# A change to a kernel

A Trainium2 kernel in raw Bass. Each change is traced through the code before it is run; then its result is given, and at the end why.

## The inputs

From the reference program:

~~~python
kernel_name = 'mk_perceiver_d1_seqx_r4_7ed362'
~~~

The reference program's inputs, by name, type and shape:

~~~text
x: float32 [1, 256, 512]
ctx_2048: float32 [1, 4096, 512]
mask_BxSx4224_bf0: bool [1, 256, 1056]
L0_xattn_wq: float32 [512, 512]
L0_xattn_wk: float32 [512, 512]
L0_xattn_wv: float32 [512, 512]
L0_xattn_wo: float32 [512, 512]
L0_attn_Wqa: float32 [512, 192]
L0_attn_g_qa: float32 [192]
L0_attn_Wqb: float32 [192, 3072]
L0_attn_Wkva: float32 [512, 192]
L0_attn_g_kva: float32 [128]
L0_attn_Wkvb: float32 [128, 4096]
L0_attn_Wo: float32 [2048, 512]
L0_ffn_router_w: float32 [512, 32]
L0_ffn_router_bias: float32 [32]
L0_ffn_w_gate: float32 [32, 512, 256]
L0_ffn_w_up: float32 [32, 512, 256]
L0_ffn_w_down: float32 [32, 256, 512]
L0_ffn_sw_gate: float32 [512, 512]
L0_ffn_sw_up: float32 [512, 512]
L0_ffn_sw_down: float32 [512, 512]
~~~

## The kernel

This version passes the check below. Parts that the changes do not touch are left out, as marked.

~~~python
from contextlib import ExitStack
import numpy as np
import concourse.bass as bass
from concourse import mybir
F32 = mybir.dt.float32
F32R = mybir.dt.float32r
ALU = mybir.AluOpType
ACT = mybir.ActivationFunctionType
AX = mybir.AxisListType.X
P = 128
T = 256
D = 512
NC = D // P
CTX = 4096
NG = CTX // 512
KEYS = CTX + T
HEADS, NOPE, ROPE, VDIM = 16, 128, 64, 128
Q_RANK, KV_RANK = 192, 128
QR2 = Q_RANK // 2
PAIRS = HEADS // 2
E, GROUPS, TOP_GROUPS, TOP, I = 32, 8, 4, 8, 256
PER = E // GROUPS
SHARED = 2
NE = E + SHARED
ROUTED_SCALE = 2.5
LN_EPS, RMS_EPS = 1e-5, 1e-6
XSCALE = 1.0 / float(np.sqrt(D))
MSCALE = float(NOPE + ROPE) ** -0.5
MASKED = -1e30
TAKEN = -3e38
T_WQ, T_WK, T_CT, T_WV, T_CN, T_WO, T_QKV, T_M = 0, 1, 2, 10, 11, 19, 20, 21
T_E = T_M + PAIRS
OFF = (0, 1280, 2304)
SLOT = 3072
X_SIZES = (1024, 1024)
Q_SIZES = (768, 768)
M_SIZES = (1024, 1024)
E_SIZES = (1280, 1024, 768)
C_ID, C_MASK, C_COS, C_SIN, C_RW, C_BIAS, C_GQ, C_GKV, C_TIE = 0, 128, 384, 640, 896, 1024, 1088, 1280, 1408
C_END = C_TIE + 2 * GROUPS * GROUPS
F01 = dict(ln1=1, s_even=2, s_new=6, pt_even=7, ot=11, ln2=12, rope=13, y=14, ln3=15, h_t=16, moe=16)
F23 = dict(q=1, s_odd=2, pt_new=6, pt_odd=7, ot=11, qkv=12, rope=13, scores=14, pt=15, ln3=30, moe=30)
F45 = dict(ln1=1, k=2, v=3, wo=4, ln2=5, c=6)
F4 = dict(q=7, o_last=15, rows=16, moe=17)
F5 = dict(k0=7, k=6, o=9, o_last=22, rows=23, moe=24)
F67 = dict(pv=1, c=2, rows=11)
F6 = dict(v=3, router=12, moe=13)
F7 = dict(rope_t=3, score=12, moe=13)
V_LN1, V_Q, V_K, V_V, V_PT, V_OT, V_LN2, V_C, V_M0 = 1, 5, 7, 9, 11, 29, 33, 37, 41
V_MLA = V_M0 + 4
PER_PAIR = 7
V_LN3 = V_MLA + (PAIRS - 1) * PER_PAIR + 4
V_H = V_LN3 + 4
class Tile:
    def __init__(self, j, s):
        self.slot = s % 2
        self.loaded = (j + (s // 2 + 1)) * 16
        self.number = j * 2 + s
    def split(self, k):
        return self.number + 1 if k < 2 else self.number + (1 - T_E)
    def free(self, k):
        return self.number - 1 if k < 2 else self.number + (-1 - T_E)
def perceiver_layer(nc, x, small, wq, wk, wv, wo, ctx_t, ctx_n, w_qkv, w_rope, w_mla, w_exp, out):
    with ExitStack() as ctx:
        def sb(name, shape, dt=F32):
            return ctx.enter_context(nc.sbuf_tensor(name, shape, dt))
        def sem(name):
            return ctx.enter_context(nc.semaphore(name))
        bank = [ctx.enter_context(nc.psum_tensor(f"bank{b}", [P, 512], F32)) for b in range(8)]
# ... lines 70 to 72 left out
        smalls = sb("smalls", [P, C_END])
# ... lines 74 to 89 left out
        sums = sb("sums", [P, 2, NG + 1])
# ... lines 91 to 101 left out
        operands = sb("operands", [P, 11776], F32R)
        def op(at, *shape):
            v = operands[:, at:at + int(np.prod(shape))]
            names = "abc"[:len(shape)]
            if len(shape) == 1:
                return v
            return v.rearrange(f"p ({' '.join(names)}) -> p {' '.join(names)}",
                               **dict(zip(names[1:], shape[1:])))
        q_hi, q_lo = op(0, NC, T), op(1024, NC, T)
        k_hi, k_lo = op(2048, NC, T), op(3072, NC, T)
        v_hi, v_lo = op(4096, 2, D), op(5120, 2, D)
        pt_hi, pt_lo = op(6144, 2, 2, 512), op(8192, 2, 2, 512)
        ot_hi, ot_lo = op(0, NC, T), op(1024, NC, T)
        qc_hi, qc_lo = op(2048, 2, T), op(2560, 2, T)
        ckr_hi, ckr_lo = op(3072, 3, T), op(3840, 3, T)
        kvc_hi, kvc_lo = ckr_hi[:, 0, :], ckr_lo[:, 0, :]
        kr_hi, kr_lo = ckr_hi[:, 1:3, :], ckr_lo[:, 1:3, :]
        mq_hi, mq_lo = op(4608, 2, T), op(5120, 2, T)
        mk_hi, mk_lo = op(5632, 2, T), op(6144, 2, T)
        qr_hi, qr_lo = op(6656, T), op(6912, T)
        mv_hi, mv_lo = op(7168, 2, 2, T), op(8192, 2, 2, T)
        mpt_hi, mpt_lo = op(9216, 2, 384), op(9984, 2, 384)
        mo_hi, mo_lo = op(10752, 2, T), op(11264, 2, T)
        h_hi, h_lo = op(0, 2, 512), op(1024, 2, 512)
        scores = sb("scores", [P, 2, KEYS])
        def row(at, n):
            return scores[:, 0, at:at + n]
        squares = row(1664, 320)
        qkv_row = row(2176, 768).rearrange("p (h n) -> p h n", h=2)
        qc_row = row(1024, 384).rearrange("p (h n) -> p h n", h=2)
        kvc_row = row(1408, 256).rearrange("p (h n) -> p h n", h=2)
        kr_cos, kr_sin = row(256, ROPE), row(320, ROPE)
        kr_row = row(384, 512).rearrange("p (h n) -> p h n", h=2)
        pair_probs = row(2176, 768).rearrange("p (h n) -> p h n", h=2)
        last_probs = row(2176, 256), row(2432, 512)
        last_pt_hi, last_pt_lo = (op(9216, 256), op(9472, 512)), (op(9984, 256), op(10240, 512))
        q_raw = scores[:, 1, 0:2048].rearrange("p (h n) -> p h n", h=2)
        q_cos = scores[:, 1, 2048:2304].rearrange("p (h n) -> p h n", h=2)
        q_sin = scores[:, 1, 2304:2560].rearrange("p (h n) -> p h n", h=2)
# ... lines 141 to 144 left out
        def route(at, n):
            return scores[:, 1, 2048 + at:2048 + at + n]
# ... lines 147 to 154 left out
        bank_full = [sem(f"bank_full{b}") for b in range(8)]
# ... lines 156 to 164 left out
        s_copied = sem("s_copied")
        s_max = sem("s_max")
        bias_ready = sem("bias_ready")
        p_ready = sem("p_ready")
        o_ready = sem("o_ready")
        res_done = sem("res_done")
        kr_zeroed = sem("kr_zeroed")
        kr_part = sem("kr_part")
        kr_done = sem("kr_done")
        rows_ready = sem("rows_ready")
        m_max_ready = sem("m_max_ready")
        m_bias_ready = sem("m_bias_ready")
        m_exp = sem("m_exp")
        m_inv_ready = sem("m_inv_ready")
        m_norm = sem("m_norm")
        rope_w_loaded = sem("rope_w_loaded")
# ... lines 181 to 186 left out
        rope_part = sem("rope_part")
# ... lines 188 to 194 left out
        stored = sem("stored")
        def split_hi(act, t, k, sizes, first=False):
            act.wait_ge((loaded_b if k else loaded_a)[t.slot], t.loaded)
            if not first:
                act.wait_ge(used[k], t.free(k))
            at, n = OFF[k], sizes[k]
            act.copy(w_hi[:, t.slot, at:at + n], raw[:, t.slot, at:at + n]).then_inc(hi_split[k], 1)
        def split_lo(eng, t, k, sizes):
            eng.wait_ge(hi_split[k], t.split(k))
            at, n = OFF[k], sizes[k]
            eng.tensor_tensor(w_lo[:, t.slot, at:at + n], raw[:, t.slot, at:at + n],
                              w_hi[:, t.slot, at:at + n].bitcast(F32), ALU.subtract) \
               .then_inc(lo_split[k], 1)
        def out_hi(act, b, full, hi, n, rows=slice(0, P), at=0, scale=1.0):
            act.wait_ge(bank_full[b], full)
            act.activation(hi, bank[b][rows, at:at + n], ACT.Copy, scale=scale).then_inc(ev_hi, 1)
        def out_lo(dve, b, number, hi, lo, n, rows=slice(0, P), at=0):
            dve.wait_ge(ev_hi, number)
            dve.tensor_tensor(lo, bank[b][rows, at:at + n], hi.bitcast(F32), ALU.subtract) \
               .then_inc(ev_lo, 1)
        def flat(v):
            return v.rearrange("p a b -> p (a b)")
        def half(h):
            return slice(h * P, h * P + P)
        def chunks(v, b, h, rows, at, n):
            return v[rows, at:at + n, half(h)], bank[b][rows, 0:n * P].rearrange("p (c n) -> p c n", c=n)
        def half_hi(act, b, full, hi, h, n, rows=slice(0, P), at=0):
            act.wait_ge(bank_full[b], full)
            to, result = chunks(hi, b, h, rows, at, n)
            act.activation(to, result, ACT.Copy).then_inc(ev_hi, 1)
        def half_lo(dve, b, number, hi, lo, h, n, rows=slice(0, P), at=0):
            dve.wait_ge(ev_hi, number)
            to, result = chunks(lo, b, h, rows, at, n)
            dve.tensor_tensor(to, result, hi[rows, at:at + n, half(h)].bitcast(F32), ALU.subtract) \
               .then_inc(ev_lo, 1)
        def tokens_hi(act, b, full, hi, h):
            for k in range(2):
                half_hi(act, b + k, full, hi, h, 2, at=2 * k)
        def tokens_lo(dve, b, number, hi, lo, h):
            for k in range(2):
                half_lo(dve, b + k, number + k, hi, lo, h, 2, at=2 * k)
        def turn_queries(eng, pair, parts):
            at = pair * P
            cos, sin = (smalls[:, c:c + 2 * P].rearrange("p (h n) -> p h n", h=2) for c in (C_COS, C_SIN))
            eng.tensor_tensor(q_cos, q_raw[:, :, at:at + P], cos, ALU.mult).then_inc(rope_part, 1)
            for a in range(2):
                to, other = a * ROPE, at + (1 - a) * ROPE
                eng.tensor_tensor(q_sin[:, :, to:to + ROPE], q_raw[:, :, other:other + ROPE],
                                  sin[:, :, to:to + ROPE], ALU.mult).then_inc(rope_part, 1)
            eng.wait_ge(rope_part, parts + 3)
            eng.tensor_tensor(q_rope, q_cos, q_sin, ALU.add).then_inc(rope_ready, 1)
        block = ctx.enter_context(nc.Block())
        @block.sync
        def _(sp):
            def load(t, src, sizes, first=False):
                for part, k, at, n in ((loaded_a, 0, 0, sizes[0]), (loaded_b, 1, sizes[0], sum(sizes[1:]))):
                    if not first:
                        sp.wait_ge(lo_split[k], t.free(k))
                    sp.dma_start(raw[:, t.slot, OFF[k]:OFF[k] + n], src[:, at:at + n]).then_inc(part[t.slot], 16)
            for h in range(2):
                sp.dma_start(res[:, h, :], x[:, h, :]).then_inc(x_loaded[h], 16)
            sp.dma_start(smalls[:, C_ID:C_MASK], small[:, C_ID:C_MASK]).then_inc(ident_loaded, 16)
            load(Tile(0, T_WQ), wq, X_SIZES, first=True)
            sp.dma_start(smalls[:, C_MASK:C_END], small[:, C_MASK:C_END]).then_inc(small_loaded, 16)
            load(Tile(0, T_WK), wk, X_SIZES, first=True)
            sp.dma_start(probs[0:QR2].rearrange("p a b c -> p (a b c)"), w_rope[0:QR2, :]).then_inc(rope_w_loaded, 16)
            with sp.Fori(0, NG // 2) as j:
                for s in range(2):
# ... lines 263 to 282 left out
        def _(pe):
            ident = smalls[:, C_ID:C_ID + P]
            def product(o, a, b, start, stop, told=None):
                ins = pe.matmul(o, a[0], b[0], start=start, stop=False)
                if told is not None:
                    ins.then_inc(told, 1)
                pe.matmul(o, a[0], b[1], start=False, stop=False)
                return pe.matmul(o, a[1], b[0], start=False, stop=stop)
            def ready(t, k):
                pe.wait_ge(lo_split[k], t.split(k))
            def wcols(t, at, n, rows=P):
                return w_hi[0:rows, t.slot, at:at + n], w_lo[0:rows, t.slot, at:at + n]
            def x_chunk(t, c, at=0, n=512):
                return wcols(t, OFF[c // 2] + (c % 2) * 512 + at, n)
            def transpose_half(src, h, b, ready_sem, count, told=None):
                pe.wait_ge(ready_sem, count)
                for c in range(NC):
                    ins = pe.transpose(bank[b + c // 2][:, (c % 2) * P:(c % 2) * P + P],
                                       src[:, h, c * P:c * P + P], ident)
                    if told is not None and c == 0:
                        ins.then_inc(told, 1)
                    if c % 2:
                        ins.then_inc(bank_full[b + c // 2], 1)
# ... lines 306 to 370 left out
            def transpose_probs(ring, exps, blocks=4, told=None):
                for h in range(2):
                    pe.wait_ge(p_ready, exps + (h + 1))
                    for k in range(blocks):
                        ins = pe.transpose(bank[2 * ring + h][:, k * P:k * P + P],
                                           probs[:, ring, h, k * P:k * P + P], ident)
                        if told is not None and h == k == 0:
                            ins.then_inc(told, 1)
                    ins.then_inc(bank_full[2 * ring + h], 1)
# ... lines 380 to 414 left out
            def transpose_q(h):
                pe.wait_ge(qc_ready, h + 1)
                for c in range(2):
                    ins = pe.transpose(bank[4 + 2 * h][0:QR2, c * P:c * P + P],
                                       qc_row[:, h, c * QR2:c * QR2 + QR2], ident)
                ins.then_inc(bank_full[4 + 2 * h], 1)
            def transpose_kv(h):
                pe.wait_ge(rows_ready, h + 1)
                pe.transpose(bank[5 + 2 * h][:, 0:P], kvc_row[:, h, :], ident)
                for d in range(2):
                    ins = pe.transpose(bank[5 + 2 * h][:, (d + 1) * P:(d + 2) * P],
                                       kr_row[:, h, d * P:d * P + P], ident)
                ins.then_inc(bank_full[5 + 2 * h], 1)
            def qkv_half(h, midway):
                t = Tile(0, T_QKV)
                for c in range(NC):
                    if c % 2 == 0:
                        pe.wait_ge(ev_lo, V_LN2 + 2 * h + c // 2)
                    if h == 0 and c % 2 == 0:
                        ready(t, c // 2)
                    ins = product(bank[2 + h][:, 0:384], (xt_hi[:, c, half(h)], xt_lo[:, c, half(h)]),
                                  wcols(t, OFF[c // 2] + (c % 2) * 384, 384), c == 0, c == NC - 1)
                    if h == 1 and c == 1:
                        ins.then_inc(used[0], 1)
                    if c == 1:
                        midway()
                ins.then_inc(bank_full[2 + h], 1)
# ... lines 442 to 455 left out
            pe.wait_ge(rope_w_lo, 2)
            pe.wait_ge(ev_lo, V_C)
            rope_queries(0, midway=lambda: transpose_q(1), told=used[1])
            transpose_kv(0)
            pe.wait_ge(ev_lo, V_C + 1)
            rope_queries(1, midway=lambda: transpose_kv(1))
            def project_pair(t, out_split):
# ... lines 463 to 477 left out
            def rope_transpose(rope, told=None):
                pe.wait_ge(rope_ready, rope)
                for h in range(2):
                    ins = pe.transpose(bank[7][:, half(h)], q_rope[:, h, :], ident)
                    if told is not None and h == 0:
                        ins.then_inc(told, 1)
                ins.then_inc(bank_full[7], 1)
            def score_pair(told=None):
                for hd in range(2):
                    for h, at, n in ((1, 0, T), (0, T, P)):
                        o = bank[2 + hd][:, at:at + n]
                        product(o, (mq_hi[:, hd, half(h)], mq_lo[:, hd, half(h)]),
                                (mk_hi[:, hd, 0:n], mk_lo[:, hd, 0:n]), True, False,
                                told if hd == 0 and h == 1 else None)
                        ins = product(o, (qr_hi[:, half(h)], qr_lo[:, half(h)]),
                                      (kr_hi[:, hd, 0:n], kr_lo[:, hd, 0:n]), False, True)
                    ins.then_inc(bank_full[2 + hd], 1)
            def transpose_pair(normed, told=None):
                for hd in range(2):
                    pe.wait_ge(m_norm, normed + 2 * (hd + 1))
                    for dst, src in ((0, T), (P, 0), (T, P)):
                        ins = pe.transpose(bank[2 + hd][:, dst:dst + P], pair_probs[:, hd, src:src + P], ident)
                        if told is not None and hd == dst == 0:
                            ins.then_inc(told, 1)
                    ins.then_inc(bank_full[2 + hd], 1)
            def values_pair(ring, number):
                for hd in range(2):
                    pe.wait_ge(ev_lo, number + hd)
                    a = slice(hd * VDIM, hd * VDIM + VDIM)
                    product(bank[5][:, hd * T:hd * T + T], (mv_hi[:, ring, 0, a], mv_lo[:, ring, 0, a]),
                            (mpt_hi[:, hd, 0:T], mpt_lo[:, hd, 0:T]), True, False)
                    ins = product(bank[5][:, hd * T + P:hd * T + T], (mv_hi[:, ring, 1, a], mv_lo[:, ring, 1, a]),
                                  (mpt_hi[:, hd, T:T + P], mpt_lo[:, hd, T:T + P]), False, True)
                ins.then_inc(bank_full[5], 1)
            def out_pair(t, first=False, last=False, halves=(0, 1)):
                ready(t, 1)
                for h in halves:
                    for hd in range(2):
                        ins = product(bank[h][:, :], (mo_hi[:, hd, half(h)], mo_lo[:, hd, half(h)]),
                                      wcols(t, OFF[1] + hd * 512, 512), first and hd == 0, last and hd == 1)
                    if last:
                        ins.then_inc(bank_full[h], 1)
                if not last and 1 in halves:
                    ins.then_inc(used[1], 1)
            def pair_step(j, s, first_out=False):
                n = j * (2 * PER_PAIR) + s * PER_PAIR
                start = isinstance(j, int) and s == 0
# ... lines 525 to 543 left out
                pair_step(j, 2)
                pair_step(j, 3)
            pair_step(0, 6)
            n = V_MLA + (PAIRS - 1) * PER_PAIR
            last = Tile(0, T_M + PAIRS - 1)
            ring = (PAIRS - 1) % 2
            def score_last(h):
                n = (h + 1) * P
                for hd in range(2):
                    o = bank[2 + h][:, hd * n:hd * n + n]
                    product(o, (mq_hi[:, hd, half(h)], mq_lo[:, hd, half(h)]),
                            (mk_hi[:, hd, 0:n], mk_lo[:, hd, 0:n]), True, False)
                    ins = product(o, (qr_hi[:, half(h)], qr_lo[:, half(h)]),
                                  (kr_hi[:, hd, 0:n], kr_lo[:, hd, 0:n]), False, True)
                ins.then_inc(bank_full[2 + h], 1)
            def transpose_last(h):
                pe.wait_ge(m_norm, 4 * (PAIRS - 1) + 2 * (h + 1))
                for k in range(2 * (h + 1)):
                    ins = pe.transpose(bank[2 + h][:, k * P:k * P + P], last_probs[h][:, k * P:k * P + P], ident)
                ins.then_inc(bank_full[2 + h], 1)
            def values_last(h):
                for hd in range(2):
                    a = slice(hd * VDIM, hd * VDIM + VDIM)
                    for key in range(h + 1):
                        p = slice((hd * (h + 1) + key) * P, (hd * (h + 1) + key + 1) * P)
                        ins = product(bank[4 + h][:, hd * P:hd * P + P],
                                      (mv_hi[:, ring, key, a], mv_lo[:, ring, key, a]),
                                      (last_pt_hi[h][:, p], last_pt_lo[h][:, p]), key == 0, key == h)
                ins.then_inc(bank_full[4 + h], 1)
            pe.wait_ge(ev_lo, n - 3)
            score_last(0)
            score_last(1)
            pe.wait_ge(ev_lo, n - 1)
            out_pair(Tile(0, T_M + PAIRS - 2), halves=(0,))
            transpose_last(0)
            out_pair(Tile(0, T_M + PAIRS - 2), halves=(1,))
            pe.wait_ge(ev_lo, n)
            values_last(0)
# ... lines 582 to 603 left out
            def transpose_hidden(s):
                pe.wait_ge(row_hidden, s + 3)
                for h in range(2):
                    for m in range(2):
                        ins = pe.transpose(bank[s][:, m * T + h * P:m * T + h * P + P],
                                           h_row[:, s, h * I + m * P:h * I + m * P + P], ident)
                ins.then_inc(bank_full[s], 1)
# ... lines 611 to 670 left out
        def _(act):
# ... lines 672 to 702 left out
            def exps(ring, at, n, sum_at):
                for h in range(2):
                    act.activation(probs[:, ring, h, 0:n], scores[:, h, at], ACT.Exp, bias=exp_bias[:, h:h + 1],
                                   scale=XSCALE, accum_out=sums[:, h, sum_at]).then_inc(p_ready, 1)
            def probs_hi(ring, full, n=512):
                for h in range(2):
                    out_hi(act, 2 * ring + h, full, pt_hi[:, ring, h, 0:n], n)
# ... lines 710 to 732 left out
            tokens_hi(act, 0, F01["ln2"], xt_hi, 0)
            split_hi(act, Tile(0, T_M), 1, M_SIZES)
            tokens_hi(act, 4, F45["ln2"], xt_hi, 1)
            def compressed_q_hi(h):
                half_hi(act, 4 + 2 * h, (F45 if h == 0 else F67)["c"], qc_hi, h, 2, rows=slice(0, QR2))
            def compressed_kv_hi(h):
                half_hi(act, 5 + 2 * h, (F45 if h == 0 else F67)["c"], ckr_hi, h, 3)
            def rope_rows(h, g):
                b = 2 * h + g
                act.wait_ge(bank_full[b], (F01 if b < 2 else F23)["rope"])
                act.copy(q_raw[:, h, g * 512:g * 512 + 512], bank[b][:, :]).then_inc(q_raw_ready, 1)
            compressed_q_hi(0)
            split_hi(act, Tile(0, T_M + 1), 0, M_SIZES)
# ... lines 746 to 752 left out
            def pair_q_hi(j, s):
                out_hi(act, 4, j * 2 + (F4["q"] + s), flat(mq_hi[:, :, :]), 512)
            def pair_k_hi(j, s):
                out_hi(act, 5, F5["k0"] if isinstance(j, int) and s == 0 else j * 4 + (F5["k"] + 2 * s),
                       flat(mk_hi[:, :, :]), 512)
            def pair_v_hi(j, s):
                out_hi(act, 6, j * 2 + (F6["v"] + s), flat(mv_hi[:, s % 2, :, :]), 512)
            def pair_exps(j, s):
                for hd in range(2):
                    act.wait_ge(m_bias_ready, j * 4 + (2 * s + hd + 1))
                    for h, at, n in ((1, 0, T), (0, T, P)):
                        k = 2 * hd + h
                        p = pair_probs[:, hd, at:at + n]
                        act.activation(p, p, ACT.Exp, bias=m_bias[:, k:k + 1], scale=q_scale[:, h:h + 1],
                                       accum_out=m_sum[:, k:k + 1]).then_inc(m_exp, 1)
            def pair_probs_hi(j, s):
                for hd in range(2):
                    out_hi(act, 2 + hd, j * 4 + (F23["pt"] + 2 * s), mpt_hi[:, hd, :], 384)
            def rope_hi(j, s):
                out_hi(act, 7, j * 2 + (F7["rope_t"] + s), qr_hi, T)
            def pair_step(j, s, sizes=M_SIZES):
                pair_exps(j, s)
                pair_q_hi(j, s + 1)
                pair_k_hi(j, s + 1)
                split_hi(act, Tile(j, T_M + s + 2), 0, sizes)
                pair_probs_hi(j, s)
                rope_hi(j, s + 1)
                pair_v_hi(j, s + 1)
                out_hi(act, 5, j * 4 + (F5["o"] + 2 * s), flat(mo_hi[:, :, :]), 512)
                split_hi(act, Tile(j, T_M + s + 1), 1, M_SIZES)
# ... lines 783 to 793 left out
            def last_exps(h):
                act.wait_ge(m_bias_ready, 2 * (PAIRS - 1) + h + 1)
                n = (h + 1) * P
                for hd in range(2):
                    k = 2 * h + hd
                    p = last_probs[h][:, hd * n:hd * n + n]
                    act.activation(p, p, ACT.Exp, bias=m_bias[:, k:k + 1], scale=q_scale[:, h:h + 1],
                                   accum_out=m_sum[:, k:k + 1]).then_inc(m_exp, 1)
            def last_probs_hi(h):
                out_hi(act, 2 + h, F23["pt"] + 2 * (PAIRS - 1), last_pt_hi[h], 256 * (h + 1))
# ... lines 804 to 815 left out
            def rows_silu(s, h):
                b = 4 + 2 * h + s
                act.wait_ge(bank_full[b], (F67 if h else F5 if s else F4)["rows"])
                act.activation(gate_act[:, s, h * I:h * I + I], bank[b][:, 0:I], ACT.Silu).then_inc(row_silu, 1)
# ... lines 820 to 851 left out
        def _(dve):
            step = [0]
            def then(ins):
                step[0] += 1
                ins.then_inc(vec, 1)
                dve.wait_ge(vec, step[0])
            def norm_stats(h, midway=None):
                then(dve.bn_stats(stat[:, h, :], res[:, h, :]))
                if midway is not None:
                    midway()
                then(dve.bn_aggr(mean_var[:, h, :], stat[:, h, :]))
                dve.tensor_scalar(var_eps[:, h:h + 1], mean_var[:, h, 1:2], LN_EPS, None, ALU.add) \
                   .then_inc(var_ready, 1)
            def normalize(h, roots):
                dve.wait_ge(rstd_ready, roots)
                dve.tensor_scalar(xn[:, h, :], res[:, h, :], mean_var[:, h, 0:1], rstd[:, h:h + 1],
                                  ALU.subtract, ALU.mult).then_inc(xn_ready, 1)
            def add_to_residual(b, full, h, number):
                dve.wait_ge(bank_full[b + h], full)
                dve.tensor_tensor(res[:, h, :], bank[b + h][:, :], res[:, h, :], ALU.add) \
                   .then_inc(res_done, 1)
                dve.wait_ge(res_done, number)
            def split_pair_lo(number, b, hi, lo):
                for k in range(2):
                    out_lo(dve, b + k, number + k, flat(hi[:, 2 * k:2 * k + 2, :]),
                           flat(lo[:, 2 * k:2 * k + 2, :]), 512)
# ... lines 878 to 914 left out
            then(dve.tensor_reduce(neg_max[:, :], row_max[:, :, :], AX, ALU.max, negate=True))
            dve.tensor_scalar(exp_bias[:, :], neg_max[:, :], XSCALE, None, ALU.mult).then_inc(bias_ready, 1)
            for k in range(2):
                split_lo(dve, Tile(0, T_CN), k, X_SIZES)
            for b in range(2):
                out_lo(dve, 4 + b, V_V + b, v_hi[:, b, :], v_lo[:, b, :], 512)
            def probs_lo(ring, number, n=512):
                for h in range(2):
                    out_lo(dve, 2 * ring + h, number + h, pt_hi[:, ring, h, 0:n], pt_lo[:, ring, h, 0:n], n)
# ... lines 924 to 931 left out
            for s in (NG - 1, NG):
                for k in range(2):
                    split_lo(dve, Tile(0, T_CN + s), k, X_SIZES)
            dve.wait_ge(p_ready, 2 * (NG + 1))
            then(dve.tensor_reduce(row_sum[:, :], sums[:, :, :], AX, ALU.add))
            then(dve.reciprocal(row_inv[:, :], row_sum[:, :]))
            dve.memset(kr_row[:, :, :], 0.0).then_inc(kr_zeroed, 1)
            def normalize_output(h):
                dve.wait_ge(bank_full[6 + h], F67["pv"])
                dve.tensor_scalar(o_row[:, h, :], bank[6 + h][:, :], row_inv[:, h:h + 1], None, ALU.mult) \
                   .then_inc(o_ready, 1)
            def center(h, midway=None):
                then(dve.bn_stats(stat[:, h, :], res[:, h, :]))
                if midway is not None:
                    midway()
                then(dve.bn_aggr(mean_var[:, h, :], stat[:, h, :]))
                dve.tensor_scalar(xn[:, h, :], res[:, h, :], mean_var[:, h, 0:1], None, ALU.subtract) \
                   .then_inc(xn_ready, 1)
                dve.tensor_scalar(var_eps[:, h:h + 1], mean_var[:, h, 1:2], LN_EPS, None, ALU.add) \
                   .then_inc(var_ready, 1)
            def gained_q(h):
                dve.wait_ge(bank_full[2 + h], F23["qkv"])
                dve.tensor_tensor(qc_row[:, h, :], bank[2 + h][:, 0:Q_RANK], smalls[:, C_GQ:C_GQ + Q_RANK],
                                  ALU.mult).then_inc(qc_ready, 1)
            def scaled_rows(h):
                dve.wait_ge(rstd_ready, 3 + h)
                dve.tensor_scalar(qkv_row[:, h, :], bank[2 + h][:, 0:384], rstd[:, h:h + 1], None, ALU.mult) \
                   .then_inc(qkv_scaled, 1)
                dve.wait_ge(qkv_scaled, h + 1)
            def mean_square(h, k):
                at, n = ((0, Q_RANK), (Q_RANK, KV_RANK))[k]
                v = qkv_row[:, h, at:at + n]
                ins = dve.tensor_tensor_reduce(squares[:, k * Q_RANK:k * Q_RANK + n], v, v, 1.0 / n, RMS_EPS, ALU.mult,
                                               ALU.add, var_eps[:, 2 + 2 * h + k:3 + 2 * h + k])
                if k == 1:
                    ins.then_inc(var_ready, 1)
            def halves_of(v):
                return v.rearrange("p (a n) -> p a n", a=2)
            def rope_keys(h):
                raw_k = halves_of(qkv_row[:, h, Q_RANK + KV_RANK:384])
                cos, sin = (halves_of(smalls[:, at + h * P:at + (h + 1) * P]) for at in (C_COS, C_SIN))
                dve.tensor_tensor(halves_of(kr_cos), raw_k, cos[:, :, 0:R2], ALU.mult).then_inc(kr_part, 1)
                for a in range(2):
                    dve.tensor_tensor(kr_sin[:, a * R2:a * R2 + R2], raw_k[:, 1 - a, :], sin[:, a, 0:R2], ALU.mult) \
                       .then_inc(kr_part, 1)
                dve.wait_ge(kr_part, 3 * h + 3)
                for hd in range(2):
                    dve.tensor_tensor(halves_of(kr_row[:, h, hd * P:hd * P + P])[:, :, hd * R2:hd * R2 + R2],
                                      halves_of(kr_cos), halves_of(kr_sin), ALU.add).then_inc(kr_done, 1)
            def kv_rows(h):
                dve.wait_ge(rstd_ready, 5 + h)
                dve.wait_ge(kr_done, 2 * h + 2)
                dve.scalar_tensor_tensor(out=kvc_row[:, h, :], in0=qkv_row[:, h, Q_RANK:Q_RANK + KV_RANK],
                                         scalar=rstd[:, 3 + 2 * h:4 + 2 * h], in1=smalls[:, C_GKV:C_GKV + KV_RANK],
                                         op0=ALU.mult, op1=ALU.mult).then_inc(rows_ready, 1)
            def query_scales():
                roots = rstd[:, 2:6].rearrange("p (h k) -> p h k", k=2)[:, :, 0]
                then(dve.tensor_tensor(q_root[:, :], roots, rstd[:, 0:2], ALU.mult))
                dve.tensor_scalar(q_neg[:, :], q_root[:, :], -MSCALE, None, ALU.mult).then_inc(q_scale_ready, 1)
                dve.tensor_scalar(q_scale[:, :], q_root[:, :], MSCALE, None, ALU.mult).then_inc(q_scale_ready, 1)
                dve.wait_ge(q_scale_ready, 2)
            def compressed_q_lo(h):
                half_lo(dve, 4 + 2 * h, V_C + h, qc_hi, qc_lo, h, 2, rows=slice(0, QR2))
            def compressed_kv_lo(h):
                half_lo(dve, 5 + 2 * h, V_C + 2 + h, ckr_hi, ckr_lo, h, 3)
            R2 = ROPE // 2
            normalize_output(0)
            tokens_lo(dve, 0, V_OT, ot_hi, ot_lo, 0)
            normalize_output(1)
            split_lo(dve, Tile(0, T_QKV), 0, Q_SIZES)
            tokens_lo(dve, 2, V_OT + 2, ot_hi, ot_lo, 1)
# ... lines 1003 to 1011 left out
            compressed_q_lo(0)
            mean_square(0, 1)
            gained_q(1)
            scaled_rows(1)
            mean_square(1, 0)
            mean_square(1, 1)
            dve.wait_ge(kr_zeroed, 1)
            rope_keys(0)
            kv_rows(0)
            compressed_q_lo(1)
            rope_keys(1)
            kv_rows(1)
            compressed_kv_lo(0)
# ... lines 1025 to 1028 left out
            query_scales()
            def masked_max(b, at, n, to, k):
                dve.tensor_tensor_reduce(to, bank[b][:, at:at + n], smalls[:, C_MASK + T - n:C_MASK + T], 1.0, TAKEN,
                                         ALU.add, ALU.max, m_max[:, k:k + 1]).then_inc(m_max_ready, 1)
            def head_bias(j, s, hd):
                dve.wait_ge(bank_full[2 + hd], j * 4 + (F23["scores"] + 2 * s))
                for h, at, n in ((1, 0, T), (0, T, P)):
                    masked_max(2 + hd, at, n, pair_probs[:, hd, at:at + n], 2 * hd + h)
                dve.wait_ge(m_max_ready, j * 8 + (4 * s + 2 * hd + 2))
                k = slice(2 * hd, 2 * hd + 2)
                dve.tensor_tensor(m_bias[:, k], m_max[:, k], q_neg[:, :], ALU.mult).then_inc(m_bias_ready, 1)
            def head_normalize(j, s, hd):
                dve.wait_ge(m_exp, j * 8 + (4 * s + 2 * hd + 2))
                k = slice(2 * hd, 2 * hd + 2)
                dve.reciprocal(m_inv[:, k], m_sum[:, k]).then_inc(m_inv_ready, 1)
                dve.wait_ge(m_inv_ready, j * 4 + (2 * s + hd + 1))
                for h, at, n in ((1, 0, T), (0, T, P)):
                    v = pair_probs[:, hd, at:at + n]
                    dve.tensor_scalar(v, v, m_inv[:, 2 * hd + h:2 * hd + h + 1], None, ALU.mult).then_inc(m_norm, 1)
            def pair_out_lo(n):
                out_lo(dve, 5, n, flat(mo_hi[:, :, :]), flat(mo_lo[:, :, :]), 512)
            def pair_qk_lo(n):
                out_lo(dve, 4, n, flat(mq_hi[:, :, :]), flat(mq_lo[:, :, :]), 512)
                out_lo(dve, 5, n + 1, flat(mk_hi[:, :, :]), flat(mk_lo[:, :, :]), 512)
            def pair_probs_lo(n):
                for hd in range(2):
                    out_lo(dve, 2 + hd, n + hd, mpt_hi[:, hd, :], mpt_lo[:, hd, :], 384)
# ... lines 1056 to 1078 left out
            def last_bias(h):
                dve.wait_ge(bank_full[2 + h], F23["scores"] + 2 * (PAIRS - 1))
                n = (h + 1) * P
                for hd in range(2):
                    masked_max(2 + h, hd * n, n, last_probs[h][:, hd * n:hd * n + n], 2 * h + hd)
                dve.wait_ge(m_max_ready, 4 * (PAIRS - 1) + 2 * (h + 1))
                k = slice(2 * h, 2 * h + 2)
                dve.tensor_scalar(m_bias[:, k], m_max[:, k], q_neg[:, h:h + 1], None, ALU.mult) \
                   .then_inc(m_bias_ready, 1)
            def last_normalize(h):
                dve.wait_ge(m_exp, 4 * (PAIRS - 1) + 2 * (h + 1))
                k = slice(2 * h, 2 * h + 2)
                dve.reciprocal(m_inv[:, k], m_sum[:, k]).then_inc(m_inv_ready, 1)
                dve.wait_ge(m_inv_ready, 2 * (PAIRS - 1) + h + 1)
                n = (h + 1) * P
                for hd in range(2):
                    v = last_probs[h][:, hd * n:hd * n + n]
                    dve.tensor_scalar(v, v, m_inv[:, 2 * h + hd:2 * h + hd + 1], None, ALU.mult) \
                       .then_inc(m_norm, 1)
            def last_probs_lo(h):
                out_lo(dve, 2 + h, n + 2 * h, last_pt_hi[h], last_pt_lo[h], 256 * (h + 1))
# ... lines 1100 to 1122 left out
            def rows_hidden(s, h):
                dve.wait_ge(row_silu, 2 * h + s + 1)
                b = 4 + 2 * h + s
                dve.tensor_tensor(h_row[:, s, h * I:h * I + I], bank[b][:, I:2 * I], gate_act[:, s, h * I:h * I + I],
                                  ALU.mult).then_inc(row_hidden, 1)
# ... lines 1128 to 1144 left out
            def pairs_of(v):
                g = v.rearrange("p (g n) -> p g n", n=PER)
                return g[:, :, 0:2], g[:, :, 2:4]
            def by2(v):
                return v[:, 0:32].rearrange("p (g n) -> p g n", n=2)
            def expert_add(j, s):
                for h in range(2):
                    b = 4 + 2 * (s % 2) + h
                    first = {4: F4, 5: F5, 6: F6, 7: F7}[b]["moe"]
                    dve.wait_ge(bank_full[b], j + (first + s // 2))
                    dve.wait_ge(res_done, j * 4 + (3 + 2 * s + h))
                    w = weights[:, h, bass.ds(j * 2 + s, 1)]
                    dve.scalar_tensor_tensor(out=res[:, h, :], in0=bank[b][:, :], scalar=w, in1=res[:, h, :],
                                             op0=ALU.mult, op1=ALU.add).then_inc(res_done, 1)
# ... lines 1159 to 1179 left out
            def cubed(v):
                return v.rearrange("p (h i k) -> p h i k", h=2, i=GROUPS)
# ... lines 1182 to 1202 left out
            def expert_hidden(j, s):
                dve.wait_ge(silu_ready, j * 2 + (s - 1))
                up = 2 * (s % 2) + 1
                dve.wait_ge(bank_full[up], j + ((F01 if s % 2 == 0 else F23)["moe"] + s // 2))
                dve.tensor_tensor(h_row[:, s % 2, :], bank[up][:, :], gate_act[:, s % 2, :], ALU.mult) \
                   .then_inc(h_ready, 1)
                dve.wait_ge(ev_hi, j * 2 + (V_H + s))
                dve.tensor_tensor(h_lo[:, s % 2, :], h_row[:, s % 2, :], h_hi[:, s % 2, :].bitcast(F32),
                                  ALU.subtract).then_inc(ev_lo, 1)
# ... lines 1212 to 1226 left out
            def root(n, at, cols):
                pool.wait_ge(var_ready, n)
                pool.tensor_tensor(rstd[:, at:at + cols], var_eps[:, at:at + cols], power[:, at:at + cols],
                                   ALU.pow).then_inc(rstd_ready, 1)
# ... lines 1231 to 1242 left out
def _rope_tables():
    half = np.arange(0, ROPE, 2, dtype=np.float32) / np.float32(ROPE)
    inv = (np.float32(1.0) / np.power(np.float32(10000.0), half)).astype(np.float32)
    ang = np.arange(T, dtype=np.float32)[:, None] * inv[None, :]
    ang = np.concatenate([ang, ang], axis=-1).astype(np.float32)
    sign = np.where(np.arange(ROPE) < ROPE // 2, np.float32(-1), np.float32(1))
    return np.cos(ang), np.sin(ang) * sign
def _chunked(w):
    return np.ascontiguousarray(w.reshape(NC, P, -1).transpose(1, 0, 2).reshape(P, -1))
def kernel(**inputs):
# ... lines 1253 to 1255 left out
    rows = a["x"][0].reshape(2, P, D).transpose(1, 0, 2)
    small = np.zeros((P, C_END), np.float32)
    small[:, C_ID:C_ID + P] = np.eye(P, dtype=np.float32)
    small[:, C_MASK + P:C_MASK + T] = np.triu(np.full((P, P), MASKED, np.float32), 1)
    cos, sin = _rope_tables()
    for at, table in ((C_COS, cos), (C_SIN, sin)):
        table = np.repeat(table.reshape(2, P, 2, 1, ROPE // 2), 2, axis=3)
        small[:, at:at + 2 * P] = table.reshape(2, P, P).transpose(1, 0, 2).reshape(P, 2 * P)
    small[:, C_RW:C_RW + NC * E] = _chunked(a["L0_ffn_router_w"])
    small[:, C_BIAS:C_BIAS + 64] = np.tile(a["L0_ffn_router_bias"], 2)[None, :]
    small[:, C_GQ:C_GQ + Q_RANK] = a["L0_attn_g_qa"][None, :]
    small[:, C_GKV:C_GKV + KV_RANK] = a["L0_attn_g_kva"][None, :]
    tie = np.tril(np.ones((GROUPS, GROUPS), np.float32), -1)
    small[:, C_TIE:C_END] = np.tile(tie.reshape(-1), 2)[None, :]
# ... lines 1270 to 1273 left out
    wqb = a["L0_attn_Wqb"].reshape(2, QR2, PAIRS, 2, NOPE + ROPE)
# ... lines 1275 to 1279 left out
            w = wqb[c, :, i]
            w_mla[i, 0:QR2, c * 256:c * 256 + 256] = w[:, :, 0:NOPE].reshape(QR2, 256)
        w_mla[i, :, 512:768] = wkvb[:, i, :, 0:NOPE].reshape(P, 256)
        w_mla[i, :, 768:1024] = wkvb[:, i, :, NOPE:].reshape(P, 256)
        w_mla[i, :, 1024:2048] = wout[i].transpose(1, 0, 2).reshape(P, 1024)
    w_rope = np.zeros((P, 2, 2, 512), np.float32)
    turned = wqb[:, :, :, :, NOPE:].reshape(2, QR2, PAIRS, 2, 2, ROPE // 2).transpose(0, 1, 2, 4, 3, 5)
    w_rope[0:QR2] = turned.reshape(2, QR2, 2, 512).transpose(1, 2, 0, 3)
    def halves(w, axis):
        return np.stack(np.split(w, 2, axis=axis))
    gate = np.concatenate([halves(a["L0_ffn_sw_gate"], 1), a["L0_ffn_w_gate"]])
    up = np.concatenate([halves(a["L0_ffn_sw_up"], 1), a["L0_ffn_w_up"]])
    down = np.concatenate([halves(a["L0_ffn_sw_down"], 0), a["L0_ffn_w_down"]])
# ... lines 1293 to 1303 left out
    args = [nc.dram_tensor(k, v.shape, F32, kind="ExternalInput").ap() for k, v in arrays.items()]
    args.append(nc.dram_tensor("out_dram", (P, 2, D), F32, kind="ExternalOutput").ap())
# ... lines 1306 to 1309 left out
~~~

## The check

Each version is built for the chip and then run in the instruction-level simulator with its race detector on. The run must end, and the outputs must be finite and agree with the reference within bounds. A version can fail by a data race, a semaphore race, a deadlock, NaN or inf, wrong values, a read of memory that it has not written, or a refusal by the build. The simulator fills memory that was never written with NaN and refuses most reads of bytes that still belong to an earlier tile.

## Change 1, to the kernel above

~~~diff
--- before.py
+++ after.py
@@ -113,9 +113,9 @@
         pt_hi, pt_lo = op(6144, 2, 2, 512), op(8192, 2, 2, 512)
         ot_hi, ot_lo = op(0, NC, T), op(1024, NC, T)
         qc_hi, qc_lo = op(2048, 2, T), op(2560, 2, T)
-        ckr_hi, ckr_lo = op(3072, 3, T), op(3840, 3, T)
+        ckr_hi, ckr_lo = op(3072, 2, T), op(3840, 2, T)
         kvc_hi, kvc_lo = ckr_hi[:, 0, :], ckr_lo[:, 0, :]
-        kr_hi, kr_lo = ckr_hi[:, 1:3, :], ckr_lo[:, 1:3, :]
+        kr_hi, kr_lo = ckr_hi[:, 1, :], ckr_lo[:, 1, :]
         mq_hi, mq_lo = op(4608, 2, T), op(5120, 2, T)
         mk_hi, mk_lo = op(5632, 2, T), op(6144, 2, T)
         qr_hi, qr_lo = op(6656, T), op(6912, T)
@@ -131,7 +131,7 @@
         qc_row = row(1024, 384).rearrange("p (h n) -> p h n", h=2)
         kvc_row = row(1408, 256).rearrange("p (h n) -> p h n", h=2)
         kr_cos, kr_sin = row(256, ROPE), row(320, ROPE)
-        kr_row = row(384, 512).rearrange("p (h n) -> p h n", h=2)
+        kr_row = row(384, 256).rearrange("p (h n) -> p h n", h=2)
         pair_probs = row(2176, 768).rearrange("p (h n) -> p h n", h=2)
         last_probs = row(2176, 256), row(2432, 512)
         last_pt_hi, last_pt_lo = (op(9216, 256), op(9472, 512)), (op(9984, 256), op(10240, 512))
@@ -168,7 +168,6 @@
         p_ready = sem("p_ready")
         o_ready = sem("o_ready")
         res_done = sem("res_done")
-        kr_zeroed = sem("kr_zeroed")
         kr_part = sem("kr_part")
         kr_done = sem("kr_done")
         rows_ready = sem("rows_ready")
@@ -233,14 +232,15 @@
         def tokens_lo(dve, b, number, hi, lo, h):
             for k in range(2):
                 half_lo(dve, b + k, number + k, hi, lo, h, 2, at=2 * k)
+        def by_head(v):
+            return v.rearrange("p h (d a n) -> p h d a n", d=2, a=2)
         def turn_queries(eng, pair, parts):
             at = pair * P
             cos, sin = (smalls[:, c:c + 2 * P].rearrange("p (h n) -> p h n", h=2) for c in (C_COS, C_SIN))
             eng.tensor_tensor(q_cos, q_raw[:, :, at:at + P], cos, ALU.mult).then_inc(rope_part, 1)
             for a in range(2):
-                to, other = a * ROPE, at + (1 - a) * ROPE
-                eng.tensor_tensor(q_sin[:, :, to:to + ROPE], q_raw[:, :, other:other + ROPE],
-                                  sin[:, :, to:to + ROPE], ALU.mult).then_inc(rope_part, 1)
+                eng.tensor_tensor(by_head(q_sin)[:, :, :, a, :], by_head(q_raw[:, :, at:at + P])[:, :, :, 1 - a, :],
+                                  by_head(sin)[:, :, :, a, :], ALU.mult).then_inc(rope_part, 1)
             eng.wait_ge(rope_part, parts + 3)
             eng.tensor_tensor(q_rope, q_cos, q_sin, ALU.add).then_inc(rope_ready, 1)
         block = ctx.enter_context(nc.Block())
@@ -288,6 +288,10 @@
                     ins.then_inc(told, 1)
                 pe.matmul(o, a[0], b[1], start=False, stop=False)
                 return pe.matmul(o, a[1], b[0], start=False, stop=stop)
+            def added(o, a, b, start, stop):
+                pe.matmul(o, a[0], b[0], start=start, stop=False, skip_group_check=True)
+                pe.matmul(o, a[0], b[1], start=False, stop=False, skip_group_check=True)
+                return pe.matmul(o, a[1], b[0], start=False, stop=stop, skip_group_check=True)
             def ready(t, k):
                 pe.wait_ge(lo_split[k], t.split(k))
             def wcols(t, at, n, rows=P):
@@ -421,9 +425,7 @@
             def transpose_kv(h):
                 pe.wait_ge(rows_ready, h + 1)
                 pe.transpose(bank[5 + 2 * h][:, 0:P], kvc_row[:, h, :], ident)
-                for d in range(2):
-                    ins = pe.transpose(bank[5 + 2 * h][:, (d + 1) * P:(d + 2) * P],
-                                       kr_row[:, h, d * P:d * P + P], ident)
+                ins = pe.transpose(bank[5 + 2 * h][:, P:2 * P], kr_row[:, h, :], ident)
                 ins.then_inc(bank_full[5 + 2 * h], 1)
             def qkv_half(h, midway):
                 t = Tile(0, T_QKV)
@@ -482,15 +484,23 @@
                     if told is not None and h == 0:
                         ins.then_inc(told, 1)
                 ins.then_inc(bank_full[7], 1)
+            def rope_scores(parts, n, first, told=None):
+                for a, b in ((qr_hi, kr_hi), (qr_hi, kr_lo), (qr_lo, kr_hi)):
+                    for hd, h, o in parts:
+                        rows = slice(hd * ROPE, hd * ROPE + ROPE)
+                        ins = pe.matmul(o, a[rows, half(h)], b[rows, 0:n],
+                                        start=first and a is qr_hi and b is kr_hi, stop=False, skip_group_check=True)
+                        if told is not None:
+                            ins.then_inc(told, 1)
+                            told = None
             def score_pair(told=None):
+                for h, at, n in ((1, 0, T), (0, T, P)):
+                    rope_scores([(hd, h, bank[2 + hd][:, at:at + n]) for hd in range(2)], n, h == 1,
+                                told if h == 1 else None)
                 for hd in range(2):
                     for h, at, n in ((1, 0, T), (0, T, P)):
-                        o = bank[2 + hd][:, at:at + n]
-                        product(o, (mq_hi[:, hd, half(h)], mq_lo[:, hd, half(h)]),
-                                (mk_hi[:, hd, 0:n], mk_lo[:, hd, 0:n]), True, False,
-                                told if hd == 0 and h == 1 else None)
-                        ins = product(o, (qr_hi[:, half(h)], qr_lo[:, half(h)]),
-                                      (kr_hi[:, hd, 0:n], kr_lo[:, hd, 0:n]), False, True)
+                        ins = added(bank[2 + hd][:, at:at + n], (mq_hi[:, hd, half(h)], mq_lo[:, hd, half(h)]),
+                                    (mk_hi[:, hd, 0:n], mk_lo[:, hd, 0:n]), False, h == 0)
                     ins.then_inc(bank_full[2 + hd], 1)
             def transpose_pair(normed, told=None):
                 for hd in range(2):
@@ -547,15 +557,27 @@
             n = V_MLA + (PAIRS - 1) * PER_PAIR
             last = Tile(0, T_M + PAIRS - 1)
             ring = (PAIRS - 1) % 2
-            def score_last(h):
-                n = (h + 1) * P
-                for hd in range(2):
-                    o = bank[2 + h][:, hd * n:hd * n + n]
-                    product(o, (mq_hi[:, hd, half(h)], mq_lo[:, hd, half(h)]),
-                            (mk_hi[:, hd, 0:n], mk_lo[:, hd, 0:n]), True, False)
-                    ins = product(o, (qr_hi[:, half(h)], qr_lo[:, half(h)]),
-                                  (kr_hi[:, hd, 0:n], kr_lo[:, hd, 0:n]), False, True)
-                ins.then_inc(bank_full[2 + h], 1)
+            def score_last():
+                def to(hd, h):
+                    n = (h + 1) * P
+                    return bank[2 + h][:, hd * n:hd * n + n]
+                def latent(hd, h, start, stop):
+                    n = (h + 1) * P
+                    return added(to(hd, h), (mq_hi[:, hd, half(h)], mq_lo[:, hd, half(h)]),
+                                 (mk_hi[:, hd, 0:n], mk_lo[:, hd, 0:n]), start, stop)
+                for h in range(2):
+                    latent(0, h, True, False)
+                for d in range(2):
+                    for a, b in ((qr_hi, kr_hi), (qr_hi, kr_lo), (qr_lo, kr_hi)):
+                        for hd in range(2):
+                            h = hd ^ d
+                            rows = slice(hd * ROPE, hd * ROPE + ROPE)
+                            ins = pe.matmul(to(hd, h), a[rows, half(h)], b[rows, 0:(h + 1) * P], start=False,
+                                            stop=d == hd == 1 and a is qr_lo, skip_group_check=True)
+                    if d == 0:
+                        latent(1, 0, False, False)
+                ins.then_inc(bank_full[2], 1)
+                latent(1, 1, False, True).then_inc(bank_full[3], 1)
             def transpose_last(h):
                 pe.wait_ge(m_norm, 4 * (PAIRS - 1) + 2 * (h + 1))
                 for k in range(2 * (h + 1)):
@@ -571,8 +593,7 @@
                                       (last_pt_hi[h][:, p], last_pt_lo[h][:, p]), key == 0, key == h)
                 ins.then_inc(bank_full[4 + h], 1)
             pe.wait_ge(ev_lo, n - 3)
-            score_last(0)
-            score_last(1)
+            score_last()
             pe.wait_ge(ev_lo, n - 1)
             out_pair(Tile(0, T_M + PAIRS - 2), halves=(0,))
             transpose_last(0)
@@ -736,7 +757,7 @@
             def compressed_q_hi(h):
                 half_hi(act, 4 + 2 * h, (F45 if h == 0 else F67)["c"], qc_hi, h, 2, rows=slice(0, QR2))
             def compressed_kv_hi(h):
-                half_hi(act, 5 + 2 * h, (F45 if h == 0 else F67)["c"], ckr_hi, h, 3)
+                half_hi(act, 5 + 2 * h, (F45 if h == 0 else F67)["c"], ckr_hi, h, 2)
             def rope_rows(h, g):
                 b = 2 * h + g
                 act.wait_ge(bank_full[b], (F01 if b < 2 else F23)["rope"])
@@ -935,7 +956,6 @@
             dve.wait_ge(p_ready, 2 * (NG + 1))
             then(dve.tensor_reduce(row_sum[:, :], sums[:, :, :], AX, ALU.add))
             then(dve.reciprocal(row_inv[:, :], row_sum[:, :]))
-            dve.memset(kr_row[:, :, :], 0.0).then_inc(kr_zeroed, 1)
             def normalize_output(h):
                 dve.wait_ge(bank_full[6 + h], F67["pv"])
                 dve.tensor_scalar(o_row[:, h, :], bank[6 + h][:, :], row_inv[:, h:h + 1], None, ALU.mult) \
@@ -965,22 +985,22 @@
                                                ALU.add, var_eps[:, 2 + 2 * h + k:3 + 2 * h + k])
                 if k == 1:
                     ins.then_inc(var_ready, 1)
-            def halves_of(v):
-                return v.rearrange("p (a n) -> p a n", a=2)
             def rope_keys(h):
-                raw_k = halves_of(qkv_row[:, h, Q_RANK + KV_RANK:384])
-                cos, sin = (halves_of(smalls[:, at + h * P:at + (h + 1) * P]) for at in (C_COS, C_SIN))
-                dve.tensor_tensor(halves_of(kr_cos), raw_k, cos[:, :, 0:R2], ALU.mult).then_inc(kr_part, 1)
+                raw_k = qkv_row[:, h, Q_RANK + KV_RANK:384]
+                cos, sin = (smalls[:, at + h * P:at + h * P + ROPE] for at in (C_COS, C_SIN))
+                dve.tensor_tensor(kr_cos, raw_k, cos, ALU.mult).then_inc(kr_part, 1)
                 for a in range(2):
-                    dve.tensor_tensor(kr_sin[:, a * R2:a * R2 + R2], raw_k[:, 1 - a, :], sin[:, a, 0:R2], ALU.mult) \
+                    to, other = a * R2, (1 - a) * R2
+                    dve.tensor_tensor(kr_sin[:, to:to + R2], raw_k[:, other:other + R2], sin[:, to:to + R2], ALU.mult) \
                        .then_inc(kr_part, 1)
                 dve.wait_ge(kr_part, 3 * h + 3)
-                for hd in range(2):
-                    dve.tensor_tensor(halves_of(kr_row[:, h, hd * P:hd * P + P])[:, :, hd * R2:hd * R2 + R2],
-                                      halves_of(kr_cos), halves_of(kr_sin), ALU.add).then_inc(kr_done, 1)
+                both = [P, 2, ROPE]
+                dve.tensor_tensor(kr_row[:, h, :].rearrange("p (d n) -> p d n", d=2),
+                                  kr_cos.unsqueeze(1).broadcast_to(both), kr_sin.unsqueeze(1).broadcast_to(both),
+                                  ALU.add).then_inc(kr_done, 1)
             def kv_rows(h):
                 dve.wait_ge(rstd_ready, 5 + h)
-                dve.wait_ge(kr_done, 2 * h + 2)
+                dve.wait_ge(kr_done, h + 1)
                 dve.scalar_tensor_tensor(out=kvc_row[:, h, :], in0=qkv_row[:, h, Q_RANK:Q_RANK + KV_RANK],
                                          scalar=rstd[:, 3 + 2 * h:4 + 2 * h], in1=smalls[:, C_GKV:C_GKV + KV_RANK],
                                          op0=ALU.mult, op1=ALU.mult).then_inc(rows_ready, 1)
@@ -993,7 +1013,7 @@
             def compressed_q_lo(h):
                 half_lo(dve, 4 + 2 * h, V_C + h, qc_hi, qc_lo, h, 2, rows=slice(0, QR2))
             def compressed_kv_lo(h):
-                half_lo(dve, 5 + 2 * h, V_C + 2 + h, ckr_hi, ckr_lo, h, 3)
+                half_lo(dve, 5 + 2 * h, V_C + 2 + h, ckr_hi, ckr_lo, h, 2)
             R2 = ROPE // 2
             normalize_output(0)
             tokens_lo(dve, 0, V_OT, ot_hi, ot_lo, 0)
@@ -1015,7 +1035,6 @@
             scaled_rows(1)
             mean_square(1, 0)
             mean_square(1, 1)
-            dve.wait_ge(kr_zeroed, 1)
             rope_keys(0)
             kv_rows(0)
             compressed_q_lo(1)
@@ -1259,7 +1278,7 @@
     small[:, C_MASK + P:C_MASK + T] = np.triu(np.full((P, P), MASKED, np.float32), 1)
     cos, sin = _rope_tables()
     for at, table in ((C_COS, cos), (C_SIN, sin)):
-        table = np.repeat(table.reshape(2, P, 2, 1, ROPE // 2), 2, axis=3)
+        table = np.tile(table, 2)
         small[:, at:at + 2 * P] = table.reshape(2, P, P).transpose(1, 0, 2).reshape(P, 2 * P)
     small[:, C_RW:C_RW + NC * E] = _chunked(a["L0_ffn_router_w"])
     small[:, C_BIAS:C_BIAS + 64] = np.tile(a["L0_ffn_router_bias"], 2)[None, :]
@@ -1283,7 +1302,7 @@
         w_mla[i, :, 768:1024] = wkvb[:, i, :, NOPE:].reshape(P, 256)
         w_mla[i, :, 1024:2048] = wout[i].transpose(1, 0, 2).reshape(P, 1024)
     w_rope = np.zeros((P, 2, 2, 512), np.float32)
-    turned = wqb[:, :, :, :, NOPE:].reshape(2, QR2, PAIRS, 2, 2, ROPE // 2).transpose(0, 1, 2, 4, 3, 5)
+    turned = wqb[:, :, :, :, NOPE:]
     w_rope[0:QR2] = turned.reshape(2, QR2, 2, 512).transpose(1, 2, 0, 3)
     def halves(w, axis):
         return np.stack(np.split(w, 2, axis=axis))
~~~

### Trace

1. Hunks in order.
- `ckr_hi, ckr_lo` shrink to `[P, 2, T]`; `kr_hi, kr_lo` become `[P, T]` views.
- `kr_row` shrinks from 512 to 256 columns of scores row 0.
- Semaphore `kr_zeroed` goes.
- `by_head` is new; the `q_sin` products use it.
- `added` is new: `product` with `skip_group_check=True`.
- `transpose_kv`: one key transpose, into columns 128:256 of bank 5 or 7.
- `rope_scores` is new; `score_pair` starts with K=64 matmuls into banks 2 and 3.
- `score_last` is rewritten and called once.
- `compressed_kv_hi/lo` move 2 chunks.
- The memset and its wait go; `rope_keys` is rewritten; `kr_done` counts 1 per h.
- Host: the cos/sin tables and `w_rope` change column order.

2. Operand ranges. `op(3072, 2, T)` covers 3072..3583 and `op(3840, 2, T)` covers 3840..4351. Both lie inside the old ranges. `kr_row` is row 384..639, inside the old 384..895. No new overlap can come from a shrink.

3. Column order of the queries. `turned` has shape (2, 96, 8, 2, 64); `reshape(2, QR2, 2, 512)` holds 4 pairs per 512 columns, so pair p occupies `q_raw` columns 128p..128p+127 as head 0 (64), head 1 (64). `np.tile(table, 2)` gives each token its 64 entries twice, which matches. `by_head` splits 128 into d=2, a=2, n=32. For a=0, columns 0:32 and 64:96 of `q_sin` take raw 32:64 and 96:128 times sin at 0:32 and 64:96, which carry sign -1. That is the rotation wanted. a=1 fills 32:64 and 96:128, so all 128 columns are written before the add.

4. Is the operand legal? `by_head(...)[:, :, :, a, :]` is `[P, 2, 2, 32]`: three free dims beside the partition, which fits a three-dim tensor_tensor pattern. The later steps stay within a row, as the Trainium skill's SBUF page demands. Pair 3 reads 384..511, pair 7 reads 896..1023; `q_raw` has 1024 per h. The two a-writes interleave but share no byte; `rope_part` still gains 3, and `parts + 3` still covers them.

5. Keys. In `rope_keys(0)`: one increment for `kr_cos`, two for `kr_sin`, then `wait_ge(kr_part, 3)`; for h=1 the wait is 6. The sin half-slices are 0:32 and 32:64 with the other half of `raw_k`, correct. The add broadcasts both over d=2 into all 128 columns of `kr_row[:, h, :]`, and increments `kr_done` once. `kv_rows(0)` waits 1, `kv_rows(1)` waits 2, so the counts agree.

Does `rope_keys(1)` overwrite `kr_cos` while the first add reads it? `kv_rows(0)` runs between them on the Vector queue and contains `dve.wait_ge(kr_done, h + 1)`, with h=0. The add has completed. The helpers `unsqueeze` and `broadcast_to` are not defined in the printed lines, and no printed line contradicts them.

6. The removed memset. It zeroed gaps in the padded keys. The new `kr_row` has no gaps: 2 × 64 = 128. The memset also came after `dve.wait_ge(p_ready, 2 * (NG + 1))`, which stays on the same queue, so the scores bytes are already read by the exps before `rope_keys` writes. The only wait for it, `wait_ge(kr_zeroed, 1)`, leaves too. PE waits `rows_ready`, incremented after `kr_done` was met, so the transpose reads finished bytes.

7. Key transposes. `kvc_row[:, h, :]` lands in columns 0:128, `kr_row[:, h, :]` in 128:256 of bank 5+2h. Partitions 0:64 and 64:128 each hold one copy of the rotated key. `half_hi(..., 2)` reads `0:256` as two chunks into `ckr[:, 0:2, half(h)]`. Nothing unwritten is read; `ev_hi` and `ev_lo` counts do not move. `kr_hi[64:128]` thus pairs head 1's query rows with the same key.

8. `score_pair`, traced. h=1: hd0 uses rows 0:64 into bank 2 columns 0:256, hd1 rows 64:128 into bank 3 columns 0:256, alternating through three operand pairs; only the first pair has start. h=0: the same with columns 256:384, start False. Each start clears the bits of its whole bank on all four quadrants (M=128), so the first write at 256:384 finds clear bits and overwrites; later ones add. The `added` matmuls are all start False and add onto set bits. Sums match the old ones. Stop falls on the h=0 region only; the skill says `last_mm` acts as 0x0, and `skip_group_check` is set on every member.

Do different row tiles meet in one bank? Bank 2 takes only rows 0:64 and bank 3 only rows 64:128; next come full-array matmuls, which use both row groups. The skill's hazard concerns different row tiles of one tiling mode. It does not arise here.

9. Waits before `score_pair` sit in `pair_step` or ahead of its first call, partly left out. The old function had no internal wait and read `mq`, `mk`, `qr`, `kr` and wrote both banks, so whatever makes them ready precedes the call; the reordering inside needs no more. `told` goes once, on the first matmul, as before; matmuls complete in program order by the skill's TensorE page. Each of `bank_full[2]` and `bank_full[3]` still gets one increment, after that bank's final write.

10. `score_last`. Before it, `pe.wait_ge(ev_lo, n - 3)`: n = 45 + 49 = 94, so 91. Pair 6's numbers run q 87, k 88, probs 89 and 90, rope 91, so q, k, qr and the last probs readers of banks 2 and 3 are done.

Sequence: `latent(0,0)` starts bank 2, columns 0:128; `latent(0,1)` starts bank 3, columns 0:256. d=0: hd0 adds to bank 2 columns 0:128; hd1 writes bank 3 columns 256:512, whose bits are clear, so overwrite then add. `latent(1,0)` overwrites bank 2 columns 128:256. d=1: hd0 (h=1) adds to bank 3 columns 0:256; hd1 (h=0) adds to bank 2 columns 128:256. `latent(1,1)` adds to bank 3 columns 256:512. All four regions get latent plus rope, with no second start.

11. Row tiles there: bank 3 is written by rows 64:128 in d=0 and rows 0:64 in d=1; bank 2 the reverse. Can they be in flight together? `latent(1, 0, False, False)` puts three full-array matmuls between, occupying both row groups, and matmuls start and complete in program order. Within each d, the two tiles keep separate banks. After d=1 `latent(1,1)` is full-array too.

`ins` at the end of d=1 is hd=1, bank 2, the last write there; `bank_full[2]` on it lets Vector read bank 2 while PE writes only bank 3. `bank_full[3]` rides on the last matmul. `last_bias` waits the unchanged count in each.

12. Matmul legality: lhsT `[64, 128]` and rhs `[64, n]` start at the same partition, 0 or 64, both allowed row tiles; n is 128 or 256, at most one bank. The output starts at partition 0.

13. Weighing: no fault found. The riskiest access is row tile 0:64 writing bank 3 in `score_last` after row tile 64:128 did; `latent(1, 0, False, False)` between them closes it. Residual doubt lies with the builder's view of the group flags and the broadcast helper. The forecast is that the version passes.

Verdict before the run: it passes the check (chance of passing: 86 in 100).

### Result

The version failed with a data race.

~~~text
PsumBankConflict: PSUM bank conflict (core 0): PE WRITE(bank3) and the earlier PE WRITE(bank3) both use PSUM bank 3, partitions 0-31, and nothing orders them: the earlier instruction is PE instruction #1298 and engine PE is only synchronized with PE instructions through #1268. PSUM collision: two Tensor Engine matmuls from different row tiles (stationary operands at SBUF partitions 64 and 0, tiling mode 64x128) write the same PSUM bank quadrant (partitions 0-127 and 0-127) without ordering. The PE array runs different row tiles of one tiling mode concurrently; on trn2 this is NRT error 1004 (PSUM_COLLISION) at 4 or more fp32 columns per matmul and silently wrong sums at 1-2 columns.
Prior Instruction I-1390 :  PE Matmult out=[dt.float32@bank3_set+256:[[512, 128], [1, 256]]] in=[dt.float32r@operands_set+756992:[[11776, 64], [1, 256]], dt.float32r@operands_set+760704:[[11776, 64], [1, 128]]] start_tensor_calc=False stop_tensor_calc=False tile_size=(64, 128) tile_position=(64, 0) 
Current Instruction I-1394 :  PE Matmult out=[dt.float32@bank3_set:[[512, 128], [1, 256]]] in=[dt.float32r@operands_set+3328:[[11776, 64], [1, 256]], dt.float32r@operands_set+6784:[[11776, 64], [1, 128]]] start_tensor_calc=False stop_tensor_calc=False tile_size=(64, 128) tile_position=(0, 0) 
~~~

## Trying a fix

The message names two PE writes of bank 3. I-1390, the earlier, has its operands at partition 64: it is the last matmul of `d=0`, `qr_lo` by `kr_hi` for head 1. I-1394, the current one, has them at partition 0: it is the first of `d=1`. PE is synchronized only through #1268, short of #1298, the earlier write. `h = hd ^ d`, added by the change, swaps the banks between the row tiles. The three matmuls of `latent(1, 0, False, False)` write bank 2 and wait for nothing, so no completion wait separates the two writes. Bank 2 is exchanged the same way. A repair can supply a completion wait before `d=1`. One increment after `d=0` covers both banks. `score_pair` keeps one row tile per bank and needs none.

~~~diff
--- before.py
+++ after.py
@@ -171,4 +171,5 @@
         kr_part = sem("kr_part")
         kr_done = sem("kr_done")
+        row_tiles_done = sem("row_tiles_done")
         rows_ready = sem("rows_ready")
         m_max_ready = sem("m_max_ready")
@@ -576,5 +577,7 @@
                                             stop=d == hd == 1 and a is qr_lo, skip_group_check=True)
                     if d == 0:
+                        ins.then_inc(row_tiles_done, 1)
                         latent(1, 0, False, False)
+                        pe.wait_ge(row_tiles_done, 1)
                 ins.then_inc(bank_full[2], 1)
                 latent(1, 1, False, True).then_inc(bank_full[3], 1)
~~~

At `d == 0` after the inner loops, `ins` is the last row-tile matmul, so `row_tiles_done` reaching 1 shows that it and the earlier matmuls have completed. The wait precedes every `d=1` write, closing both bank exchanges. It cannot deadlock, since its increment is issued first, and it has no other increment. One semaphore replaces the removed `kr_zeroed`. The remaining risk is a later fault hidden by this one, such as wrong values; the traced sums and counts make that unlikely. Chance of passing: 90 in 100.

The patched version passed the check.

The passing run confirms that the completion wait satisfies the check on both banks; it does not show that the earlier program fails on hardware. The patch cures the fault. The wait puts the start of `d=1` after the end of the `d=0` row tiles, while `latent(1, 0, False, False)` may still be issued before the wait. No other printed place needs the same wait.

## Why change 1 failed

The deciding rule is on the Trainium skill's PSUM page: different row tiles must not write one bank quadrant at the same time, and software must synchronize them. Disjoint columns of the bank do not help.

Before the change, `score_last` used operands of all 128 rows, with the keys padded by zeros, so no second row tile existed.

A true overlap raises error 1004 on trn2 at 4 or more fp32 columns per matmul, as here. Whether the three full-array matmuls already prevent it on a chip was not run.

The trace in hindsight. Step 11 found the exact pair of row tiles in bank 3 and dismissed it: "puts three full-array matmuls between, occupying both row groups, and matmuls start and complete in program order." That took queue order for a completed write. Ordered starts and ordered ends do not say that one matmul ends before a later one starts, and the skill's TensorE page describes back-to-back matmuls overlapping fill and drain. The printed `score_last` of the failing version has no `wait_ge` at all, which was enough to show it; the patched version adds one.

Step 13 repeated the error by naming `latent(1, 0, False, False)` as the closing line. Step 8 was right for one `score_pair` call: there bank 2 takes only rows 0:64 and bank 3 only rows 64:128. Step 10 mislabels its count: q 87, k 88 and rope 91 are pair 7's, made in `pair_step(0, 6)`, with pair 6's probs at 89 and 90. The wait at 91 stands.

To carry over. When a change splits matmuls into row tiles, as here with K=64, list which row tile writes each PSUM bank; if two different ones of one tiling mode write the same bank quadrant, look between them for a semaphore wait that covers the completion of the earlier write or an explicit drain, and do not count intervening full-array matmuls as either.
